# A change to a kernel

A Trainium2 kernel in raw Bass. Each change is traced through the code before it is run; then its result is given, and at the end why.

## The inputs

From the reference program:

~~~python
kernel_name = 'mk_cond_seq_d2_seqx_r8_4e81e3'
~~~

The reference program's inputs, by name, type and shape:

~~~text
x: float32 [2, 512, 144]
cond_1152: float32 [2, 144]
L0_cond_w_adaln: float32 [144, 864]
L0_cond_b_adaln: float32 [864]
L0_cond_w_qkv: float32 [144, 432]
L0_cond_b_qkv: float32 [432]
L0_cond_w_proj: float32 [144, 144]
L0_cond_b_proj: float32 [144]
L0_cond_w_gate: float32 [144, 4]
L0_cond_w1: float32 [4, 144, 576]
L0_cond_b1: float32 [4, 576]
L0_cond_w2: float32 [4, 576, 144]
L0_cond_b2: float32 [4, 144]
L1_cond_w_qkv: float32 [144, 432]
L1_cond_b_qkv: float32 [432]
L1_cond_w_proj: float32 [144, 144]
L1_cond_b_proj: float32 [144]
L1_cond_w_fc1: float32 [144, 576]
L1_cond_b_fc1: float32 [576]
L1_cond_w_fc2: float32 [576, 144]
L1_cond_b_fc2: float32 [144]
L1_cond_w_ada: float32 [144, 864]
L1_cond_b_ada: float32 [864]
~~~

## The kernel

This version passes the check below. Parts that the changes do not touch are left out, as marked.

~~~python
from contextlib import ExitStack
import concourse.bass as bass
from concourse import mybir
F32 = mybir.dt.float32
BF16 = mybir.dt.bfloat16
I32 = mybir.dt.int32
ALU = mybir.AluOpType
ACT = mybir.ActivationFunctionType
AX = mybir.AxisListType
P = 128
B, N, C = 2, 512, 144
NT = N // P
NH, HD = 16, 9
CR = C - P
E, HID = 4, 4 * C
CH = E * HID // P
E2 = E // 2
CHH = CH // 2
CH1 = -(-HID // P)
QKV = 3 + NT // 2
L = 2
EPS = 1e-6
SCALE = HD ** -0.5
PARTS = 3
PAIRS = PARTS * PARTS * HD
MROW = 96
MPARTS = 2
SROWS = MROW + MPARTS
G = 4
HG = NH // G
UNIT_LEAD = 6
OW = 32
STACK = {0: ((0, 2), (16, 1), (32, 0)), 1: ((49, 1), (65, 0)), 2: ((82, 0),)}
BIAS_ROWS = (48, 81, 98)
ROWS = 99
MASK1, MASK2 = 49, 82
WCOLS = {}
_at = 0
for _name, _n in (("qkv0", 3 * C), ("proj0", C), ("gate", E), ("w1", E * HID),
                  ("qkv1", 3 * C), ("proj1", C), ("fc1", HID)):
    WCOLS[_name] = (_at, _n)
    _at += _n
WN = _at
def schedule():
    s = [("ada", 0, 0), ("ln", 0, 0), ("ada", 0, 1), ("ada", 0, 2), ("turn", 0, 0, "a"), ("ln", 0, 1),
         ("qkv", 0, 0, 0, QKV), ("turn", 0, 1, "a"), ("ada", 1, 0), ("ada", 1, 1), ("qkv", 0, 1, 0, QKV), ("ada", 1, 2)]
    s += [("max", 0, u) for u in range(UNIT_LEAD)]
    for l in range(L):
        n0 = B * l
        after = {(4, 3): [("osplit", l, 0)], (5, 0): [("turn", l, 0, "a")], (5, 2): [("proj", l, 0), ("ln", l, 2)],
                 (7, 0): [("turn", l, 0, "b")]}
        if l == 0:
            after[7, 1] = [("gate", 0)]
        else:
            after[0, 3] = [("turn", l, 1, "a")]
            after[1, 0] = [("qkv", l, 1, 0, 1)]
            after[1, 1] = [("qkv", l, 1, 1, 2)]
            after[1, 2] = [("qkv", l, 1, 2, 3)]
            after[1, 3] = [("qkv", l, 1, 3, QKV)]
        for g in range(B * HG):
            for k in range(NT):
                s += [("slot", n0, g, k)] + after.get((g, k), [])
        s += [("tail", n0, 0)]
        if l == 0:
            s += [("tail", n0, 1), ("tail", n0, 2), ("osplit", l, 1), ("fc1", 0, 0, 0, CHH),
                  ("turn", l, 1, "a"), ("fc2", 0, 0, 0, 0, NT), ("proj", l, 1), ("ln", l, 3), ("fc2", 0, 0, 1, 0, NT),
                  ("fc1", 0, 1, 0, CHH), ("turn", l, 1, "b"), ("fc2", 0, 1, 0, 0, NT), ("gate", 1), ("fc2", 0, 1, 1, 0, NT),
                  ("ln", 1, 0), ("fc1", 1, 0, 0, CHH), ("turn", 1, 0, "a"), ("fc2", 1, 0, 0, 0, NT), ("qkv", 1, 0, 0, QKV),
                  ("fc2", 1, 0, 1, 0, NT)]
            s += [("fc1", 1, 1, 0, 5), ("max", B, 0), ("fc1", 1, 1, 5, 7), ("max", B, 1), ("fc1", 1, 1, 7, CHH)]
            for j in range(2 * NT):
                s += [("max", B, 2 + j // 2, j % 2 * NT // 2, (j % 2 + 1) * NT // 2),
                      ("fc2", 1, 1, j // NT, j % NT, j % NT + 1)]
            s += [("ln", 1, 1)]
            s += [("max", B, u) for u in range(6, UNIT_LEAD)]
        else:
            s += [("tail", n0, 1), ("tail", n0, 2), ("osplit", l, 1), ("mlp1", 0, 0, 0, 3), ("turn", l, 1, "a"),
                  ("proj", l, 1), ("ln", l, 3), ("mlp1", 0, 0, 3, CH1), ("mlp2", 0), ("turn", l, 1, "b"), ("mlp1", 1, 0, 0, CH1), ("mlp2", 1)]
    return s
SCHED = schedule()
LATE0, LATE1 = 10, 6
PIECES = (((0, G), (G, NH)), tuple((h, h + G) for h in range(0, NH, G)))
PIECES_AT = (((0, 1), (0, 3), (1, 1), (1, 3)), ((2, 0), (2, 1), (2, 3), (3, 1)))
def pieces_after(stage):
    if stage[0] == "qkv" and stage[2] == 0 and stage[4] == QKV:
        return [(B * stage[1], piece) for piece in range(len(PIECES[0]))]
    if stage[0] == "slot" and stage[2:] in PIECES_AT[stage[1] // B]:
        return [(stage[1] + 1, PIECES_AT[stage[1] // B].index(stage[2:]))]
    return []
def unit_of(stage):
    u = stage[2] if stage[0] == "max" else NT * stage[2] + stage[3] + UNIT_LEAD if stage[0] == "slot" else None
    return u if u is not None and u < B * NH else None
def tiles_of(stage):
    return stage[3:5] if stage[0] == "max" and len(stage) > 3 else (0, NT)
def turns_pair(stage):
    if stage[0] not in ("max", "slot") or tiles_of(stage)[1] < NT:
        return None
    u = stage[2] if stage[0] == "max" else NT * stage[2] + stage[3] + UNIT_LEAD
    return (NH * stage[1] + u) // 2 - 1 if u % 2 == 0 and 2 <= u <= B * NH else None
def finishes(stage):
    if stage[0] == "slot" and stage[2]:
        return stage[2] - 1, stage[3]
    if stage[0] == "tail":
        return B * HG - 1, stage[2]
    return None, None
def banks_used(stage):
    kind, s, t = stage[0], 0, 0
    if kind == "ada":
        t = B if stage[1:] == (0, 0) else 1
    elif kind == "turn":
        t = 2
    elif kind == "qkv":
        t = stage[4] - stage[3]
    elif kind == "proj":
        s = NT // 2
    elif kind == "gate":
        s = 1
    elif kind in ("fc1", "mlp1"):
        t = stage[4] - stage[3]
    elif kind == "fc2":
        s = stage[5] - stage[4]
    elif kind == "mlp2":
        s = NT
    if kind == "slot":
        t += G
    u = unit_of(stage)
    if u is not None:
        s += tiles_of(stage)[1] - tiles_of(stage)[0]
    if turns_pair(stage) is not None:
        t += 1
    if finishes(stage)[1] == 2:
        s += 1
    return s, t
S_AT, T_AT = [0], [0]
for _stage in SCHED:
    _s, _t = banks_used(_stage)
    S_AT.append(S_AT[-1] + _s)
    T_AT.append(T_AT[-1] + _t)
WHERE = {}
for _i, _stage in enumerate(SCHED):
    WHERE[_stage] = _i
PAIR_STAGE = [i for i, stage in enumerate(SCHED) if turns_pair(stage) is not None]
def pair_turned(pair):
    return T_AT[PAIR_STAGE[pair] + 1]
def tile_used(i):
    _, l, b, buf = SCHED[i]
    if buf == "b":
        return max(j for j, s in enumerate(SCHED)
                   if j > i and (s[:2] == ("fc1" if l == 0 else "mlp1", b)))
    first = min(j for j, s in enumerate(SCHED) if j > i and s[0] in ("qkv", "proj"))
    return max(j for j, s in enumerate(SCHED) if s[:3] == SCHED[first][:3])
BACK_STAGE = [i for i, stage in enumerate(SCHED) if finishes(stage)[1] == 2]
def turned_back(gn):
    return S_AT[BACK_STAGE[gn] + 1]
def scores_ended(n):
    n0, b = n - n % B, n % B
    return T_AT[WHERE[("slot", n0, HG * (b + 1) - 1, NT - 1)]] + G
def hidden_parts(e):
    lo, parts = (e % E2) * HID, []
    while lo < (e % E2 + 1) * HID:
        hi = min((lo // P + 1) * P, (e % E2 + 1) * HID)
        parts.append((lo // P, lo % P, lo % P + hi - lo))
        lo = hi
    return parts
def added_before(i):
    same = [j for j in range(i) if SCHED[j][0] == "fc2" and SCHED[j][1] == SCHED[i][1] and
            SCHED[j][4] < SCHED[i][5] and SCHED[i][4] < SCHED[j][5]]
    return same[-1] + 1 if same else i
def turned_at(i):
    kind, b = SCHED[i][0], SCHED[i][2 if SCHED[i][0] in ("qkv", "proj") else 1]
    buf = "a" if kind in ("qkv", "proj") else "b"
    return T_AT[max(j for j in range(i) if SCHED[j][0] == "turn" and SCHED[j][2:] == (b, buf)) + 1]
def hidden_made(i, c):
    for j in range(i - 1, -1, -1):
        if SCHED[j][0] in ("fc1", "mlp1") and SCHED[j][3] <= c < SCHED[j][4]:
            return T_AT[j] + c - SCHED[j][3] + 1
def build(nc, t, out):
    ctx = ExitStack()
    with ctx:
        def sb(name, shape, dt=F32):
            return ctx.enter_context(nc.sbuf_tensor(name, shape, dt))
        def sem(name):
            return ctx.enter_context(nc.semaphore(name))
        banks = [ctx.enter_context(nc.psum_tensor(f"bank{i}", [P, 512], F32)) for i in range(8)]
        S_BANKS, T_BANKS, O_BANKS = banks[0:3], banks[3:6], banks[6:8]
        NS, NTB = len(S_BANKS), len(T_BANKS)
        qk_dram = nc.dram_tensor("qk_parts", (B * L, 2, PARTS, HD * NH, N), BF16, kind="Internal").ap()
        mod_dram = nc.dram_tensor("modulation", (L, 3, B, 2, C), F32, kind="Internal").ap()
# ... lines 189 to 193 left out
        before = sb("before", [P, E, E])
# ... lines 195 to 201 left out
        wfc1 = sb("wfc1", [P, HID])
        wfc2 = sb("wfc2", [P, CH1, C])
        wstk = sb("wstk", [ROWS, WN], BF16)
        b2bc = sb("b2bc", [P, E, C])
# ... lines 206 to 231 left out
        rec = sb("rec", [P, NT, G])
        big = sb("big", [P, CHH * N])
        hmid = big[:, :].rearrange("p (c n) -> p c n", n=N)
        wraw = big[0:ROWS, 0:WN]
        qkf, qkp = [], []
        for place in (prob, prob, prob, big):
            qkf.append(place[:, 0:3 * N].rearrange("p (c n) -> p c n", c=3))
            qkp.append(place[:, 3 * N:3 * N + 9 * N // 2].bitcast(BF16)
                       .rearrange("p (c i n) -> p c i n", c=3, i=PARTS))
        stats = sb("stats", [P, B, NT, 6])
# ... lines 242 to 261 left out
        ld_raw = [sem("ld_raw0"), sem("ld_raw1")]
        ld_w = [sem(f"ld_w{l}") for l in range(L)]
        c_ready = sem("c_ready")
        buf_ready = sem("buf_ready")
        v_ready = [sem(f"v_ready{b}") for b in range(B)]
        s_full, s_free = sem("s_full"), sem("s_free")
        t_full, t_free = sem("t_full"), sem("t_free")
        silu_exp = sem("silu_exp")
        silu_done = sem("silu_done")
        mod_out = sem("mod_out")
        mod_in = [[sem(f"mod_in{l}{part}") for part in range(3)] for l in range(L)]
        w_split = sem("w_split")
        w_ready = sem("w_ready")
        pool_step = sem("pool_step")
# ... lines 276 to 289 left out
        dve_step = sem("dve_step")
# ... lines 291 to 293 left out
        def _(sp):
            def row(v):
                return v.rearrange("(a n) -> a n", a=1)
# ... lines 297 to 307 left out
            late = [(mod_in[l][part], mod[l][:, :, 2 * part:2 * part + 2, :], mod_dram[l, part].partition_broadcast(P))
                    for l, part in ((0, 1), (0, 2))]
            late += [(ld_w[0], wproj[0][:, :], t["L0_cond_w_proj"][0:P]), (ld_w[0], wgate[:, :], t["L0_cond_w_gate"][0:P])]
            late += [(ld_w[0], w1[:, e * HID:(e + 1) * HID], t["L0_cond_w1"][e, 0:P, :]) for e in range(E)]
            for k in range(0, CH, CH // 3):
                late.append((ld_w[0], w2[:, k * C:(k + CH // 3) * C].rearrange("p (k c) -> p k c", c=C),
                             w2f[:, k:k + CH // 3, :]))
            late += [(ld_w[0], b2bc[:, :, :], t["L0_cond_b2"].partition_broadcast(P)),
                     (ld_w[1], wqkv[1][:, :], t["L1_cond_w_qkv"][0:P]),
                     (ld_w[1], wproj[1][:, :], t["L1_cond_w_proj"][0:P]),
                     (ld_w[1], wfc1[:, :], t["L1_cond_w_fc1"][0:P]),
                     (ld_w[1], wfc2[:, 0:full, :], t["L1_cond_w_fc2"][0:full * P].rearrange("(k p) c -> p k c", p=P)),
                     (ld_w[1], wfc2[0:HID - full * P, full, :], t["L1_cond_w_fc2"][full * P:HID]),
                     (ld_w[1], bfc2[:, :], t["L1_cond_b_fc2"].partition_broadcast(P))]
            late += [(mod_in[1][part], mod[1][:, :, 2 * part:2 * part + 2, :], mod_dram[1, part].partition_broadcast(P))
                     for part in range(3)]
            assert len(late) == LATE0 + LATE1 + 3 * L - 1
            for i, stage in enumerate(SCHED):
                if stage[0] == "qkv":
# ... lines 327 to 373 left out
        def _(pool):
            G_ = nc.gpsimd
            sources = {"qkv0": ("L0_cond_w_qkv", "L0_cond_b_qkv"), "proj0": ("L0_cond_w_proj", "L0_cond_b_proj"),
                       "gate": ("L0_cond_w_gate", None), "w1": ("L0_cond_w1", "L0_cond_b1"),
                       "qkv1": ("L1_cond_w_qkv", "L1_cond_b_qkv"), "proj1": ("L1_cond_w_proj", "L1_cond_b_proj"),
                       "fc1": ("L1_cond_w_fc1", "L1_cond_b_fc1")}
            def load_raw(name):
                done = ld_raw[name != "qkv0"]
# ... lines 382 to 397 left out
            def link(ins):
                step[0] += 1
                ins.then_inc(pool_step, 1)
                pool.wait_ge(pool_step, step[0])
            def split_weights(a, n):
                raw, stk = wraw[:, a:a + n], wstk[:, a:a + n]
                link(G_.tensor_copy(stk, raw))
                link(G_.tensor_scalar(stk, stk, mask1[0:ROWS, 0:1], 0.0, ALU.mult, ALU.add))
                link(G_.tensor_tensor(raw, raw, stk, ALU.add))
                link(G_.tensor_copy(stk, raw))
                link(G_.tensor_scalar(stk, stk, mask2[0:ROWS, 0:1], 0.0, ALU.mult, ALU.add))
                return G_.tensor_tensor(stk, raw, stk, ALU.add)
# ... lines 410 to 425 left out
            pool.wait_ge(ld_raw[0], 16 * 6)
            split_weights(*WCOLS["qkv0"]).then_inc(w_split, 1)
            pool.wait_ge(w_split, 1)
            pair_of_ones = 0x3F803F80
            for b in range(B):
# ... lines 431 to 441 left out
            pool.wait_ge(ld_raw[1], 16 * (5 * 3 + 3 * E + 5 * 3))
            for k, (name, last) in enumerate((("proj0", "gate"), ("w1", "w1"), ("qkv1", "fc1"))):
                a = WCOLS[name][0]
                split_weights(a, sum(WCOLS[last]) - a).then_inc(w_split, 1)
        @block.vector
        def _(dve):
            V = nc.vector
            step = [0]
            def link(ins):
                step[0] += 1
                ins.then_inc(dve_step, 1)
                dve.wait_ge(dve_step, step[0])
            def take(at):
                dve.wait_ge(s_full, at + 1)
                return S_BANKS[at % NS]
            turn_stages = [i for i, stage in enumerate(SCHED) if stage[0] == "turn"]
            prepared = [0]
            def natural_free():
                if prepared[0]:
                    dve.wait_ge(t_full, T_AT[turn_stages[prepared[0] - 1] + 1])
                prepared[0] += 1
            def split_stack(src):
                col = {part: [r for rows in STACK.values() for r, q in rows if q == part] for part in range(PARTS)}
                at = {part: [stN[:, :, r:r + CR] for r in rows] for part, rows in col.items()}
                yield V.tensor_copy(at[0][0], src)
                V.tensor_copy(at[0][1], at[0][0]).then_inc(main_ready, 1)
                V.tensor_copy(at[0][2], at[0][0])
                yield V.tensor_tensor(rest[:, :, :], src, at[0][0], ALU.subtract)
                yield V.tensor_copy(at[1][0], rest[:, :, :])
                yield V.tensor_copy(at[1][1], at[1][0])
                V.tensor_tensor(at[2][0], rest[:, :, :], at[1][0], ALU.subtract).then_inc(nat_ready, 1)
            def heads_innermost(l):
                a = WCOLS[f"qkv{l}"][0]
                for src, dst in ((wqkv[l][:, :], wqk[l][:, :]), (wstk[:, a:a + 3 * C], wqk_stk[l][:, :])):
                    for w in range(2):
                        ins = V.tensor_copy(dst[:, w * P:(w + 1) * P].rearrange("p (d h) -> p d h", h=NH),
                                      src[:, w * C:(w + 1) * C].rearrange("p (h d) -> p d h", d=HD)[:, 0:HD - 1, :])
                    ins = V.tensor_copy(dst[:, 2 * P:2 * C], src[:, HD - 1:2 * C:HD])
                ins.then_inc(w_ready, 1)
# ... lines 481 to 490 left out
                def centre(tiles):
                    for k in tiles:
                        ins = V.scalar_tensor_tensor(hN[:, k, :], x[:, b, k, :], mv[:, b, k, 0:1],
                                                     mod[l][:, b, scale, :], ALU.subtract, ALU.mult)
                    return ins
# ... lines 496 to 501 left out
                        centre([newton])
                    yield V.tensor_tensor(nw[:, bs, 0, :], r, r, ALU.mult)
                    if amid and newton == 1:
                        centre([3])
                    yield V.scalar_tensor_tensor(nw[:, bs, 1, :], nw[:, bs, 0, :], -0.5, var[:, bs, :],
                                                 ALU.mult, ALU.mult)
                    yield V.scalar_tensor_tensor(r, nw[:, bs, 1, :], 1.5, r, ALU.add, ALU.mult)
                if not amid:
                    dve.wait_ge(t_free, T_AT[WHERE[("ada", 0, 0)] + 1])
                    yield centre(range(NT))
                yield from norm_end(l, b, shift)
            def norm_end(l, b, shift):
                for k in range(NT):
                    ins = V.scalar_tensor_tensor(hN[:, k, :], hN[:, k, :], rs[:, b, k:k + 1], mod[l][:, b, shift, :],
                                                 ALU.mult, ALU.add)
                yield ins
                yield from split_stack(hN[:, :, P:C])
            def norm_again(l, b, shift, scale):
                natural_free()
                for k in range(NT):
                    ins = V.scalar_tensor_tensor(hN[:, k, :], x[:, b, k, :], mv[:, b, k, 0:1], mod[l][:, b, scale, :],
                                                 ALU.subtract, ALU.mult)
                yield ins
                yield from norm_end(l, b, shift)
            waiting = []
            def advance():
                while waiting:
                    gen, last = waiting[0]
                    if last is not None:
                        dve.wait_ge(dve_step, last)
                    ins = next(gen, None)
                    if ins is not None:
                        step[0] += 1
                        ins.then_inc(dve_step, 1)
                        waiting[0] = (gen, step[0])
                        return
                    waiting.pop(0)
            def finish():
                while waiting:
                    advance()
            def run(gen):
                finish()
                waiting.append((gen, None))
                finish()
            def split_max_first(pair, s_at):
                if pair >= 2:
                    dve.wait_ge(t_full, pair_turned(pair - 2))
                dve.wait_ge(s_free, s_at)
                V.tensor_copy(mpart[:, pair % 2, 0, :], nmax[:, pair % 2, :]).then_inc(m_first, 1)
            def split_max_second(pair):
                dve.wait_ge(m_first, pair + 1)
                V.tensor_tensor(mpart[:, pair % 2, 1, :], nmax[:, pair % 2, :], mpart[:, pair % 2, 0, :],
                                ALU.subtract).then_inc(m_split, 1)
            def gate_rows(l, b, gate, tiles):
                return mod[l][:, b, gate, :].unsqueeze(1).to_broadcast([P, tiles, C])
            def split_chunk(n, c, copied):
                rows = (P, P, 2 * NH)[c]
                f, q = qkf[n][0:rows, c, :], qkp[n]
                dve.wait_ge(t_free, copied)
                yield V.tensor_tensor(f, f, q[0:rows, c, 0, :], ALU.subtract)
                yield V.tensor_copy(q[0:rows, c, 1, :], f)
                V.tensor_tensor(q[0:rows, c, 2, :], f, q[0:rows, c, 1, :], ALU.subtract).then_inc(qk_split, 1)
            def add_experts(b):
                yield V.tensor_tensor(y[:, :, :], y[:, :, :], gate_rows(0, b, 5, NT), ALU.mult)
                yield V.tensor_tensor(x[:, b], x[:, b], y[:, :, :], ALU.add)
            def add_mlp(b):
                yield V.tensor_tensor(y[:, :, :], y[:, :, :], gate_rows(1, b, 5, NT), ALU.mult)
                V.tensor_tensor(x[:, b], x[:, b], y[:, :, :], ALU.add).then_inc(x_ready, 1)
            for r in BIAS_ROWS:
                V.memset(stN[:, :, r:r + 1], 1.0)
            V.memset(ones[:, :], 1.0)
            V.memset(siluBr[:, :, :], 1.0)
            link(V.memset(Va[0][:, :, :, :], 0.0))
            V.memset(Va[0][:, :, :, HD:HD + 1], 1.0).then_inc(v_ready[0], 1)
            for i, stage in enumerate(SCHED):
                kind, s_at = stage[0], S_AT[i]
                if kind == "ada":
                    if stage[1:] == (0, 0):
                        dve.wait_ge(silu_exp, 2)
                        V.tensor_scalar(ex[:, :], ex[:, :], 1.0, None, ALU.add)
                        link(V.tensor_scalar(exr[:, :], exr[:, :], 1.0, None, ALU.add))
                        V.reciprocal(ex[:, :], ex[:, :])
                        link(V.reciprocal(exr[:, :], exr[:, :]))
                        V.tensor_tensor(cT[:, :], cT[:, :], ex[:, :], ALU.mult)
                        link(V.tensor_tensor(cTr[:, :], cTr[:, :], exr[:, :], ALU.mult))
                        for b in range(B):
                            V.tensor_scalar(siluB[:, b, :], ones[:, :], cT[:, b:b + 1], None, ALU.mult)
                            ins = V.tensor_scalar(siluBr[0:CR, b, :], ones[0:CR, :], cTr[:, b:b + 1], None, ALU.mult)
                        ins.then_inc(silu_done, 1)
                elif kind == "ln":
                    _, l, which = stage
                    b = which % B
                    for part in range(3):
                        if l or which >= B and part:
                            dve.wait_ge(mod_in[l][part], 16)
                    at = 3 * (which // B)
                    if stage == ("ln", 0, 0):
                        for c in range(B):
                            dve.wait_ge(ld_x[c], 16)
                        waiting.append((norm(slice(0, B), l, b, at, at + 1, amid=False), None))
                    elif stage == ("ln", 0, 1):
                        waiting.append((norm_again(l, b, at, at + 1), None))
                    else:
                        waiting.append((norm(slice(b, b + 1), l, b, at, at + 1), None))
                elif kind == "turn":
                    finish()
                    if prepared[0] == 1:
                        dve.wait_ge(ld_qkv, 16)
                        dve.wait_ge(w_split, 1)
                        heads_innermost(0)
                elif kind == "qkv":
                    _, l, b, first, last = stage
                    n = B * l + b
                    chunks = [c for c in range(3) if first <= c < last]
                    if n == B * L - 1:
                        for c in chunks:
                            waiting.append((split_chunk(n, c, T_AT[i] + c - first + 1), None))
                        continue
                    finish()
                    steps = [split_chunk(n, c, T_AT[i] + c + 1) for c in chunks]
                    made = [0] * 3
                    for part in range(PARTS):
                        for c in chunks:
                            if part:
                                dve.wait_ge(dve_step, made[c])
                            ins = next(steps[c], None)
                            if ins is not None:
                                step[0] += 1
                                ins.then_inc(dve_step, 1)
                                made[c] = step[0]
                elif kind == "osplit":
                    _, l, b = stage
                    finish()
                    natural_free()
                    run(split_stack(oN[b][:, :, P:C]))
                elif kind == "proj":
                    _, l, b = stage
                    dve.wait_ge(mod_in[l][1], 16)
                    for k in range(NT // 2):
                        bank = take(s_at + k)
                        V.tensor_tensor(attn[:, 2 * k:2 * k + 2, :], bank[:, 0:2 * C].rearrange("p (t c) -> p t c", t=2),
                                        gate_rows(l, b, 2, 2), ALU.mult).then_inc(s_free, 1)
                    dve.wait_ge(s_free, s_at + NT // 2)
                    link(V.tensor_tensor(x[:, b], x[:, b], attn[:, :, :], ALU.add))
                elif kind == "gate":
                    b = stage[1]
                    bank = take(s_at)
                    V.tensor_copy(lg[:, :, :], bank[:, 0:NT * E].rearrange("p (t e) -> p t e", e=E)).then_inc(s_free, 1)
                    dve.wait_ge(s_free, s_at + 1)
                    me = lg[:, :, :].unsqueeze(3).to_broadcast([P, NT, E, E])
                    other = lg[:, :, :].unsqueeze(2).to_broadcast([P, NT, E, E])
                    V.tensor_tensor(cmp[:, 0], other, me, ALU.is_gt)
                    V.tensor_tensor(cmp[:, 1], other, me, ALU.is_equal)
                    link(V.tensor_reduce(gmax[:, :], lg[:, :, :], AX.X, ALU.max))
                    V.tensor_tensor(lg[:, :, :], lg[:, :, :], gmax[:, :].unsqueeze(2).to_broadcast([P, NT, E]),
                                    ALU.subtract).then_inc(logit_ready, 1)
                    early = before[:, :, :].unsqueeze(1).to_broadcast([P, NT, E, E])
                    link(V.tensor_tensor(cmp[:, 1], cmp[:, 1], early, ALU.mult))
                    link(V.tensor_tensor(cmp[:, 0], cmp[:, 0], cmp[:, 1], ALU.add))
                    link(V.tensor_reduce(rank[:, :, :], cmp[:, 0], AX.X, ALU.add))
                    dve.wait_ge(gate_exp, b + 1)
                    link(V.scalar_tensor_tensor(gex[:, :, :], rank[:, :, :], 2.0, gex[:, :, :], ALU.is_lt, ALU.mult))
                    link(V.tensor_reduce(gsum[:, :], gex[:, :, :], AX.X, ALU.add))
                    link(V.reciprocal(gsum[:, :], gsum[:, :]))
                    V.tensor_tensor(cw[b][:, :, :], gex[:, :, :], gsum[:, :].unsqueeze(2).to_broadcast([P, NT, E]),
                                    ALU.mult).then_inc(cw_ready, 1)
                elif stage == ("fc1", 0, 1, 0, CHH):
                    dve.wait_ge(ld_w[1], 16 * LATE1)
                    dve.wait_ge(w_split, 4)
                    heads_innermost(1)
                elif kind == "fc2":
                    _, b, half, e2, lo, hi = stage
                    if half == 0 and e2 == 0 and lo == 0:
                        dve.wait_ge(cw_ready, b + 1)
                        dve.wait_ge(ld_w[0], 16 * LATE0)
                        finish()
                        for e in range(E):
                            for k in range(NT):
                                if e == 0:
                                    ins = V.tensor_scalar(y[:, k, :], b2bc[:, 0, :], cw[b][:, k, 0:1], None, ALU.mult)
                                else:
                                    ins = V.scalar_tensor_tensor(y[:, k, :], b2bc[:, e, :], cw[b][:, k, e:e + 1],
                                                                 y[:, k, :], ALU.mult, ALU.add)
                            link(ins)
                    e = E2 * half + e2
                    dve.wait_ge(s_free, S_AT[added_before(i)])
                    for k in range(lo, hi):
                        bank = take(s_at + k - lo)
                        V.scalar_tensor_tensor(y[:, k, :], bank[:, 0:C], cw[b][:, k, e:e + 1], y[:, k, :],
                                               ALU.mult, ALU.add).then_inc(s_free, 1)
                        for _ in range(3):
                            advance()
                    dve.wait_ge(s_free, S_AT[i + 1])
                    if half and e2 and hi == NT:
                        waiting.append((add_experts(b), None))
                elif kind == "mlp2":
                    b = stage[1]
                    if b:
                        finish()
                        dve.wait_ge(x_ready, b)
                    for k in range(NT):
                        bank = take(s_at + k)
                        V.tensor_tensor(y[:, k, :], bank[:, 0:C], bfc2[:, :], ALU.add).then_inc(s_free, 1)
                        if b < B - 1:
                            for _ in range(4):
                                advance()
                        elif k % 2:
                            pair = slice(k - 1, k + 1)
                            dve.wait_ge(s_free, s_at + k + 1)
                            link(V.tensor_tensor(y[:, pair, :], y[:, pair, :], gate_rows(1, b, 5, 2), ALU.mult))
                            V.tensor_tensor(x[:, b, pair, :], x[:, b, pair, :], y[:, pair, :],
                                            ALU.add).then_inc(x_ready, 1)
                    if b < B - 1:
                        waiting.append((add_mlp(b), None))
                u = unit_of(stage)
                if u is not None:
                    pair, odd = (NH * stage[1] + u) // 2, u % 2
                    half = pair % 2
                    for k in range(*tiles_of(stage)):
                        bank = take(s_at + k - tiles_of(stage)[0])
                        V.tensor_reduce(nmax[:, half, odd * NT + k:odd * NT + k + 1], bank[:, :], AX.X, ALU.max,
                                        negate=True).then_inc(s_free, 1)
                        if k == 0 and not odd and u:
                            split_max_first(pair - 1, s_at)
                        elif k == 1 and not odd and u:
                            split_max_second(pair - 1)
                        else:
                            advance()
                            if stage[1] and u < B * NH // 2:
                                advance()
                if turns_pair(stage) is not None and u is None:
                    split_max_first(turns_pair(stage), s_at)
                    split_max_second(turns_pair(stage))
                g, k = finishes(stage)
                if k == 1 and kind == "tail":
                    gn = HG * stage[1] + g
                    dve.wait_ge(p_used, NT * (gn + 1))
                    dve.wait_ge(s_full, turned_back(gn - 2))
                    V.tensor_copy(oT[:, gn % 2, :], O_BANKS[gn % 2][:, :]).then_inc(o_copied, 1)
                if k == 2:
                    b, hg = g // HG, g % HG
                    at = S_AT[i + 1] - 1
                    o = take(at)[:, :].rearrange("p (t g w) -> p t g w", t=NT, g=G)
                    link(V.reciprocal(rec[:, :, :], o[:, :, :, HD]))
                    dst = oN[b][:, :, hg * G * HD:(hg + 1) * G * HD].rearrange("p t (g d) -> p t g d", d=HD)
                    V.tensor_tensor(dst, o[:, :, :, 0:HD], rec[:, :, :].unsqueeze(3).to_broadcast([P, NT, G, HD]),
                                    ALU.mult).then_inc(s_free, 1)
                    dve.wait_ge(s_free, at + 1)
        @block.scalar
        def _(act):
            A = nc.scalar
            last_use = {}
            def take(at):
                act.wait_ge(t_full, at + 1)
                return T_BANKS[at % NTB]
            act.dma_start(cT[:, :], t["cond_1152"][:, 0:P].rearrange("b c -> c b"),
                          allow_slow_non_contiguous=True).then_inc(ld_c, 16)
            act.dma_start(cTr[:, :], t["cond_1152"][:, P:C].rearrange("b c -> c b"),
                          allow_slow_non_contiguous=True).then_inc(ld_c, 16)
            for i, stage in enumerate(SCHED):
                kind, t_at = stage[0], T_AT[i]
                if kind == "ada":
                    _, l, part = stage
                    if stage[1:] == (0, 0):
                        act.wait_ge(ld_c, 32)
                        A.activation(ex[:, :], cT[:, :], ACT.Exp, scale=-1.0).then_inc(silu_exp, 1)
                        A.activation(exr[:, :], cTr[:, :], ACT.Exp, scale=-1.0).then_inc(silu_exp, 1)
                    for j in range(B if stage[1:] == (0, 0) else 1):
                        bank = take(t_at + j)
                        for r in range(2):
                            bias = 1.0 if 2 * part + r in (1, 4) else 0.0
                            cols = slice(r * C, (r + 1) * C)
                            if stage[1:] == (0, 0):
                                ins = A.activation(mod[0][:, j, r, :], bank[:, cols], ACT.Copy, bias=bias)
                            else:
                                ins = A.activation(mod_row[l, part][:, r, :], bank[0:B, cols], ACT.Copy, bias=bias)
                        ins.then_inc(t_free, 1)
                elif kind == "turn":
                    _, l, b, buf = stage
                    key = buf if buf == "a" else (buf, b)
                    if key in last_use:
                        j = last_use[key]
                        if SCHED[j][0] == "proj":
                            act.wait_ge(s_full, S_AT[j + 1])
                        else:
                            act.wait_ge(t_full, T_AT[j + 1])
# ... lines 788 to 791 left out
                    A.activation(hS[buf][b][:, :], bank[0:ROWS, 0:N // 2].bitcast(BF16), ACT.Copy).then_inc(t_free, 1)
                elif kind == "qkv":
                    _, l, b, first, last = stage
                    n = B * l + b
# ... lines 796 to 799 left out
                    if n == B + 1 and first == 0:
                        act.wait_ge(s_full, S_AT[WHERE[("fc2", 1, 1, 1, NT - 1, NT)] + 1])
                    for c in range(first, last):
                        bank = take(t_at + c - first)
# ... lines 804 to 808 left out
                        if c == 3 and n < B:
                            act.wait_ge(v_ready[n], 1)
                        elif c == 3:
                            act.wait_ge(p_used, NT * HG * (n - 1))
                        k = c - 3
                        A.activation(Va[b][:, 2 * k:2 * k + 2, :, 0:HD],
                                     bank[:, 0:2 * C].rearrange("p (t h d) -> p t h d", t=2, d=HD),
                                     ACT.Copy).then_inc(t_free, 1)
                elif kind == "gate":
                    b = stage[1]
                    act.wait_ge(logit_ready, b + 1)
                    if b:
                        act.wait_ge(cw_ready, b)
                    A.activation(gex[:, :, :], lg[:, :, :], ACT.Exp).then_inc(gate_exp, 1)
                elif kind in ("fc1", "mlp1"):
                    lo, hi = stage[3:5]
                    prev = [j for j in range(i) if SCHED[j][0] in ("fc2", "mlp2")]
                    if prev and lo == 0:
                        act.wait_ge(s_full, S_AT[prev[-1] + 1])
                    if stage[:2] == ("mlp1", 0) and lo == 0:
                        act.wait_ge(qk_out[B * L - 1], 4 * 16)
                    if kind == "fc1" and stage[1:] == (0, 0, 0, CHH):
                        act.wait_ge(w_split, 4)
                    for c in range(lo, hi):
                        rows = P if kind == "fc1" else min(P, HID - c * P)
                        bank = take(t_at + c - lo)
                        A.activation(hmid[0:rows, c, :], bank[0:rows, :], ACT.Gelu_apprx_tanh).then_inc(t_free, 1)
                if kind == "slot":
                    _, n0, g, k = stage
                    done = NT * (HG * n0 + g) + k
                    if g == 0 and k == 0:
                        act.wait_ge(qk_out[1 if n0 == 0 else B], 4 * 16)
                    for j in range(G):
                        bank = take(t_at + j)
# ... lines 843 to 865 left out
        def _(pe):
            M = nc.tensor
            turns = [0]
            from_attention = set()
            def fill_s(at):
                if at >= NS:
                    pe.wait_ge(s_free, at - NS + 1)
                return S_BANKS[at % NS]
            def fill_t(at):
                if at >= NTB:
                    pe.wait_ge(t_free, at - NTB + 1)
                return T_BANKS[at % NTB]
            def stacked(name, lo, hi):
                a, _ = WCOLS[name]
                return wstk[:, a + lo:a + hi]
            def second(n0, g, k):
                gn = HG * n0 + g
                b, h0 = g // HG, G * (g % HG)
                if k == 0 and gn >= 2:
                    pe.wait_ge(o_copied, gn - 1)
                pe.wait_ge(t_free, T_AT[WHERE[("slot", n0, g, k)]] + G)
                for j in range(G):
                    ins = M.matmul(O_BANKS[gn % 2][OW * j:OW * (j + 1), :], Va[b][:, k, h0 + j, :],
                                   probs[:, k % 2, j, :], start=(k == 0), stop=(k == NT - 1), skip_group_check=True)
                ins.then_inc(p_used, 1)
            for i, stage in enumerate(SCHED):
                kind, s_at, t_at = stage[0], S_AT[i], T_AT[i]
                if kind == "ada":
                    _, l, part = stage
# ... lines 895 to 900 left out
                    for j, (rows, main, others) in enumerate(outs):
                        bank = fill_t(t_at + j)
                        M.matmul(bank[0:rows, 0:2 * C], main, wada[l][:, cols], start=True, stop=False)
                        M.matmul(bank[0:rows, 0:2 * C], others, wadar[l][:, cols], start=False, stop=True)\
                            .then_inc(t_full, 1)
                elif kind == "turn":
                    _, l, b, buf = stage
                    turns[0] += 1
# ... lines 909 to 921 left out
                    ins.then_inc(t_full, 1)
                elif kind == "qkv":
                    _, l, b, first, last = stage
                    h, s = hT["a"][b], hS["a"][b]
                    turned = turned_at(i)
                    pe.wait_ge(t_free, turned - 1)
                    pe.wait_ge(w_ready, 1 + l)
                    pe.wait_ge(*((ld_qkv, 16) if l == 0 else (ld_w[1], 16 * LATE1)))
                    for c, lo, cols in ((0, 0, P), (1, P, P), (2, 2 * P, 2 * NH)):
                        if first <= c < last:
# ... lines 932 to 936 left out
                    for k2 in range(max(first - 3, 0), last - 3):
# ... lines 938 to 944 left out
                        ins.then_inc(t_full, 1)
                elif kind == "proj":
                    _, l, b = stage
                    h, s = hT["a"][b], hS["a"][b]
                    turned = turned_at(i)
                    pe.wait_ge(t_free, turned - 1)
                    pe.wait_ge(w_split, 2 if l == 0 else 4)
                    pe.wait_ge(ld_w[l], 16 * (LATE1 if l else LATE0))
                    for k2 in range(NT // 2):
                        bank = fill_s(s_at + k2)
                        for k in range(2):
                            at = slice((2 * k2 + k) * P, (2 * k2 + k + 1) * P)
                            M.matmul(bank[:, k * C:(k + 1) * C], h[:, at], wproj[l][:, :], start=True, stop=False)
                            if k2 == 0 and k == 0:
                                pe.wait_ge(t_free, turned)
                            ins = M.matmul(bank[:, k * C:(k + 1) * C], s[:, at], stacked(f"proj{l}", 0, C),
                                           start=False, stop=True)
                        ins.then_inc(s_full, 1)
                elif kind == "gate":
                    b = stage[1]
                    h, s = hT["b"][b], hS["b"][b]
# ... lines 966 to 972 left out
                    ins.then_inc(s_full, 1)
                elif kind in ("fc1", "mlp1"):
                    b = stage[1]
                    h, s = hT["b"][b], hS["b"][b]
                    name, w, base = ("w1", w1, CHH * stage[2]) if kind == "fc1" else ("fc1", wfc1, 0)
                    first, last = stage[3:5]
                    pe.wait_ge(w_split, 3 if kind == "fc1" else 4)
                    turned = turned_at(i)
                    pe.wait_ge(t_free, turned - 1)
                    for c in range(first, last):
                        rows = P if kind == "fc1" else min(P, HID - c * P)
                        lo = (base + c) * P
                        bank = fill_t(t_at + c - first)
# ... lines 986 to 988 left out
                        M.matmul(bank[0:rows, :], stacked(name, lo, lo + rows), s[:, :], start=False, stop=True)\
                            .then_inc(t_full, 1)
                elif kind in ("fc2", "mlp2"):
                    b = stage[1]
                    first, last = stage[4:6] if kind == "fc2" else (0, NT)
                    for k in range(first, last):
# ... lines 995 to 997 left out
                            else:
                                parts = [(c, 0, min(P, HID - c * P)) for c in range(CH1)]
                            for c, lo, hi in parts:
                                if k == first:
                                    pe.wait_ge(t_free, hidden_made(i, c))
                                if kind == "fc2":
                                    chunk = CHH * stage[2] + c
                                    w = w2[lo:hi, chunk * C:(chunk + 1) * C]
                                else:
# ... lines 1007 to 1012 left out
                for k4 in range(NT):
# ... lines 1014 to 1022 left out
                    if kind == "slot":
                        _, n0, g, k = stage
                        b, h0 = g // HG, G * (g % HG)
                        if k == 0 and k4 % 2 == 0:
                            pair = (NH * n0 + G * g + k4) // 2
                            pe.wait_ge(m_in[pair % 4], 16 * (pair // 4 + 1))
                        bank = fill_t(t_at + k4)
                        M.matmul(bank[:, :], Ks[b][0:SROWS, h0 + k4, k * P:(k + 1) * P], Qs[b][0:SROWS, h0 + k4, :],
                                 start=True, stop=True).then_inc(t_full, 1)
                if kind == "slot" and (g or k):
                    second(n0, *((g, k - 1) if k else (g - 1, NT - 1)))
                if kind == "tail" and stage[2] == 0:
                    second(stage[1], B * HG - 1, NT - 1)
                pair = turns_pair(stage)
# ... lines 1037 to 1042 left out
                if k == 2:
                    gn = HG * stage[1] + g
                    pe.wait_ge(o_copied, gn + 1)
                    bank = fill_s(S_AT[i + 1] - 1)
                    for q in range(NT):
                        ins = M.transpose(bank[:, q * P:(q + 1) * P], oT[:, gn % 2, q * P:(q + 1) * P], ident[:, :])
                    ins.then_inc(s_full, 1)
def kernel(**inputs):
# ... lines 1051 to 1056 left out
    for name, value in inputs.items():
        a = _np.ascontiguousarray(value)
        arrays[f"in_{name}_dram"] = a
        args[name] = nc.dram_tensor(f"in_{name}_dram", a.shape, _mybir.dt.from_np(a.dtype),
                                    kind="ExternalInput").ap()
    out = nc.dram_tensor("out_0_dram", (B, N, C), F32, kind="ExternalOutput").ap()
# ... lines 1063 to 1066 left out
~~~

## The check

Each version is built for the chip and then run in the instruction-level simulator with its race detector on. The run must end, and the outputs must be finite and agree with the reference within bounds. A version can fail by a data race, a semaphore race, a deadlock, NaN or inf, wrong values, a read of memory that it has not written, or a refusal by the build. The simulator fills memory that was never written with NaN and refuses most reads of bytes that still belong to an earlier tile.

## Change 1, to the kernel above

~~~diff
--- before.py
+++ after.py
@@ -74,8 +74,8 @@
             s += [("ln", 1, 1)]
             s += [("max", B, u) for u in range(6, UNIT_LEAD)]
         else:
-            s += [("tail", n0, 1), ("tail", n0, 2), ("osplit", l, 1), ("mlp1", 0, 0, 0, 3), ("turn", l, 1, "a"),
-                  ("proj", l, 1), ("ln", l, 3), ("mlp1", 0, 0, 3, CH1), ("mlp2", 0), ("turn", l, 1, "b"), ("mlp1", 1, 0, 0, CH1), ("mlp2", 1)]
+            s += [("tail", n0, 1), ("tail", n0, 2), ("osplit", l, 1), ("mlp1", 0, 0, 0, 2), ("turn", l, 1, "a"),
+                  ("proj", l, 1), ("ln", l, 3), ("mlp1", 0, 0, 2, CH1), ("mlp2", 0), ("turn", l, 1, "b"), ("mlp1", 1, 0, 0, CH1), ("mlp2", 1)]
     return s
 SCHED = schedule()
 LATE0, LATE1 = 10, 6
@@ -564,7 +564,8 @@
             def add_experts(b):
                 yield V.tensor_tensor(y[:, :, :], y[:, :, :], gate_rows(0, b, 5, NT), ALU.mult)
                 yield V.tensor_tensor(x[:, b], x[:, b], y[:, :, :], ALU.add)
-            def add_mlp(b):
+            def add_mlp(b, read):
+                dve.wait_ge(s_free, read)
                 yield V.tensor_tensor(y[:, :, :], y[:, :, :], gate_rows(1, b, 5, NT), ALU.mult)
                 V.tensor_tensor(x[:, b], x[:, b], y[:, :, :], ALU.add).then_inc(x_ready, 1)
             for r in BIAS_ROWS:
@@ -665,10 +666,12 @@
                     link(V.reciprocal(gsum[:, :], gsum[:, :]))
                     V.tensor_tensor(cw[b][:, :, :], gex[:, :, :], gsum[:, :].unsqueeze(2).to_broadcast([P, NT, E]),
                                     ALU.mult).then_inc(cw_ready, 1)
-                elif stage == ("fc1", 0, 1, 0, CHH):
-                    dve.wait_ge(ld_w[1], 16 * LATE1)
-                    dve.wait_ge(w_split, 4)
-                    heads_innermost(1)
+                elif kind in ("fc1", "mlp1"):
+                    finish()
+                    if stage == ("fc1", 0, 1, 0, CHH):
+                        dve.wait_ge(ld_w[1], 16 * LATE1)
+                        dve.wait_ge(w_split, 4)
+                        heads_innermost(1)
                 elif kind == "fc2":
                     _, b, half, e2, lo, hi = stage
                     if half == 0 and e2 == 0 and lo == 0:
@@ -712,7 +715,7 @@
                             V.tensor_tensor(x[:, b, pair, :], x[:, b, pair, :], y[:, pair, :],
                                             ALU.add).then_inc(x_ready, 1)
                     if b < B - 1:
-                        waiting.append((add_mlp(b), None))
+                        waiting.append((add_mlp(b, S_AT[i + 1]), None))
                 u = unit_of(stage)
                 if u is not None:
                     pair, odd = (NH * stage[1] + u) // 2, u % 2
~~~

### Trace

1. The diff, hunk by hunk.
 - `schedule()`, layer 1: `("mlp1", 0, 0, 0, 3)` becomes `("mlp1", 0, 0, 0, 2)` and `("mlp1", 0, 0, 3, CH1)` becomes `("mlp1", 0, 0, 2, CH1)`. This touches T_AT, the T banks, `hmid`, `t_full` and `t_free`.
 - `add_mlp(b, read)` gains `dve.wait_ge(s_free, read)` ahead of its first access to `y`.
 - The vector branch for `("fc1", 0, 1, 0, CHH)` widens to every fc1 and mlp1 stage. It calls `finish()` first, and the `heads_innermost(1)` part sits under an inner test.
 - The append passes `S_AT[i + 1]` as `read`.

2. Chunk counts. HID = 576, so CH1 = 5. The old split was chunks 0..2 and 3..4; the new one is 0..1 and 2..4. `banks_used` gives t = `stage[4] - stage[3]`, so 2 and 3, again 5 in all. Call the T count before the first part T. That part uses uses T, T+1. The turn (two banks) uses T+2, T+3. The second part uses T+4..T+6, and the count ends at T+7 as before. Only the turn and chunk 2 move. PE's `fill_t` and ACT's `take` both index by `t_at + ...` modulo 3, so the bank pairing follows the schedule on both sides.

3. Does `mlp2` for b = 0 wait for the right gelu? `hidden_made(i, c)` walks backwards to a stage with `SCHED[j][3] <= c < SCHED[j][4]`. For c = 0 it passes the part (2,5) and finds (0,2), giving T+1. For c = 1 it gives T+2. For c = 2 it finds (2,5) at T+4 and gives T+5; c = 4 gives T+7. ACT increments `t_free` once per bank in that order, so each value marks the right chunk.

4. Does the ACT side keep its guards on `hmid`? The waits on `s_full` and on `qk_out[B * L - 1]` fire on `lo == 0`, which the first part still has. The second part, with lo = 2, follows on the same queue, so the wait precedes it. PE reads `hT["b"][0]` in both parts; `turned_at` picks the last `("turn", .., 0, "b")`, at (7,0) of layer 1, for both. `tile_used` for that turn takes the max over `s[:2] == ("mlp1", 0)`, which is still the second part. No printed line names the literal tuple with 3. Lines 986 to 988 and 788 to 791 are left out, and the printed indices around them are all formulas.

5. Does the widened `elif` capture a stage that another branch handled? fc1 and mlp1 stages matched no other branch in the vector loop; `unit_of`, `turns_pair` and `finishes` return nothing for them. `fc2` and `mlp2` are compared separately. The only fc1 stage that ran code still runs it, after `finish()`.

6. What does each new `finish()` drain, and can it block?
 - `fc1 0,0,0`: follows `osplit`, whose `run` ends in `finish()`; nothing is queued.
 - `fc1 0,1,0`: the norm from `("ln", 0, 3)` is drained before `heads_innermost(1)`.
 - `fc1 1,0,0`: `add_experts(0)` and the norm from `("ln", 1, 0)` are drained; the next stage is a turn that would have drained them.
 - `fc1 1,1,0,5` and `1,1,5,7` and `1,1,7,CHH`: `qkv` of n = 2 ends its chunks itself, `fc2 1,0,1` has half = 0 so it queues nothing, and `max` queues nothing.
 - `mlp1 0,0,0,2`: after `osplit`, nothing queued.
 - `mlp1 0,0,2,5`: the norm from `("ln", 1, 3)` is drained.
 - `mlp1 1,0,0,5`: after a turn, nothing queued.

7. Can the two moved norms deadlock? Norm's opening is partly left out. The printed `natural_free` waits for `t_full` of the preceding turn in prepared order. For `("ln", 0, 3)` that is `("turn", 0, 1, "a")`; for `("ln", 1, 3)` it is `("turn", 1, 1, "a")`. Both turns come before the `proj` whose banks the vector engine has already taken, so PE has issued them. Their `stN` source comes from the earlier `osplit` split. While the norm runs, PE can go on through mlp1, whose T banks ACT frees, and then into mlp2, where `fill_s` lets three S banks fill before it waits for the vector engine. ACT's waits in mlp1 are on PE and on DMAs, none on a later vector step. The cycle does not close. The `natural_free` calls keep their order, so `prepared` pairs with the same turns.

8. Which orderings did the old interleaving supply that are now gone? Previously the norm steps ran among the `mlp2` adds, and their `dve_step` waits fell between the writes `V.tensor_tensor(y[:, k, :], bank[:, 0:C], bfc2...)` and `add_mlp`. Now `waiting` is empty during `mlp2` of b = 0, all `advance()` calls do nothing, and `add_mlp` is the first thing run at `("turn", 1, 1, "b")`. Its first instruction reads all of `y`. The Trainium skill (VectorE page) states that the DRAIN does not make a same-engine read after write safe, so a wait or an explicit drain is needed. Is one there? `dve.wait_ge(s_free, read)` stands before the yield, with read = `S_AT[i + 1]`. Every one of the four writes of `y` carries `then_inc(s_free, 1)`.

9. Is `read` reached exactly by those writes? `mlp2` has s = NT = 4, so S_AT[i+1] = S_AT[i] + 4, and the vector engine increments `s_free` once per S bank. All increments of `s_free` in printed code are on this one engine, in S order; `proj` counts two, `finishes` one, `unit_of` one per tile. The wait needs all earlier increments including the fourth write, and none from later stages. So it neither passes early nor hangs. As the waits elsewhere (`dve.wait_ge(s_free, s_at + NT // 2)`) use the same scheme, the new one introduces no second incrementer. The variable `i` is evaluated at the append, not when the generator runs, so a later value cannot slip in.

10. After `add_mlp`: its second instruction follows `waiting[0] = (gen, step[0])` and the `dve_step` wait, so the multiply is complete before the add reads `y`. The final add increments `x_ready`; `mlp2` of b = 1 does `finish()` and `dve.wait_ge(x_ready, b)` before overwriting `y`. That write-after-read is closed.

11. Does the first `mlp2` write of `y` still follow earlier readers? The last ones are in `add_experts(1)`. Its second step is yielded, so `advance()` waits on its `dve_step` before popping the generator, many stages back. For layer 0, `fc2` orders `y` by its own `dve.wait_ge(s_free, S_AT[added_before(i)])` and a closing `S_AT[i + 1]` wait, so the drained norm there is not needed for order. `add_experts` starts after that closing wait.

12. Does draining earlier let the norm read an unfinished `x`? `proj` ends with `link(V.tensor_tensor(x[:, b], ...))`, complete before `ln` queues. For `("ln", 1, 0)`, `add_experts(0)` is popped only after its last step's wait. `hN`/`stN` overwrites are behind `natural_free` as before. `heads_innermost(1)` writes `wqk[1]` and `wqk_stk[1]`, disjoint from norm buffers, and its waits on `ld_w[1]` and `w_split` are unchanged.

13. Weighing. No operand, buffer or memory size changes, so the build has nothing new to refuse on the printed lines. The riskiest new access is the read of `y` by `add_mlp` once no norm steps separate it from the `mlp2` writes; `dve.wait_ge(s_free, read)` with `S_AT[i + 1]` closes it. The drained norms wait only on turns already issued. What remains is the left-out part of `norm` and the hidden lines. The forecast is a pass.

Verdict before the run: it passes the check (chance of passing: 92 in 100).

### Result

The version passed the check.

## Why change 1 passed

A near version failed with a data race:

~~~text
RaceCondition: Single-core race (core 0)
READ(y) without proper synchronization with prior op WRITE(y) which is DVE instruction #821, but this READ is only synchronized with DVE instructions through #820.
Prior Instruction I-1994 : DVE TensorTensor wait:S[s_full]>=316 out=[dt.float32@y_set+144:[[576, 128], [1, 144]]] in=[dt.float32@bank0_set:[[512, 128], [1, 144]], dt.float32@bfc2_set:[[144, 128], [1, 144]]] op=AluOpType.add  update:S[s_free]++1
Current Instruction I-1999 : DVE TensorTensor out=[dt.float32@y_set:[[576, 128], [1, 576]]] in=[dt.float32@y_set:[[576, 128], [1, 576]], dt.float32@mod1_set+720:[[1728, 128], [0, 4], [1, 144]]] op=AluOpType.mult  update:S[dve_step]++1
~~~

From that version to this one:

~~~diff
--- before.py
+++ after.py
@@ -75,6 +75,6 @@
             s += [("max", B, u) for u in range(6, UNIT_LEAD)]
         else:
-            s += [("tail", n0, 1), ("tail", n0, 2), ("osplit", l, 1), ("mlp1", 0, 0, 0, 3), ("turn", l, 1, "a"),
-                  ("proj", l, 1), ("ln", l, 3), ("mlp1", 0, 0, 3, CH1), ("mlp2", 0), ("turn", l, 1, "b"), ("mlp1", 1, 0, 0, CH1), ("mlp2", 1)]
+            s += [("tail", n0, 1), ("tail", n0, 2), ("osplit", l, 1), ("mlp1", 0, 0, 0, 2), ("turn", l, 1, "a"),
+                  ("proj", l, 1), ("ln", l, 3), ("mlp1", 0, 0, 2, CH1), ("mlp2", 0), ("turn", l, 1, "b"), ("mlp1", 1, 0, 0, CH1), ("mlp2", 1)]
     return s
 SCHED = schedule()
@@ -565,5 +565,6 @@
                 yield V.tensor_tensor(y[:, :, :], y[:, :, :], gate_rows(0, b, 5, NT), ALU.mult)
                 yield V.tensor_tensor(x[:, b], x[:, b], y[:, :, :], ALU.add)
-            def add_mlp(b):
+            def add_mlp(b, read):
+                dve.wait_ge(s_free, read)
                 yield V.tensor_tensor(y[:, :, :], y[:, :, :], gate_rows(1, b, 5, NT), ALU.mult)
                 V.tensor_tensor(x[:, b], x[:, b], y[:, :, :], ALU.add).then_inc(x_ready, 1)
@@ -715,5 +716,5 @@
                                             ALU.add).then_inc(x_ready, 1)
                     if b < B - 1:
-                        waiting.append((add_mlp(b), None))
+                        waiting.append((add_mlp(b, S_AT[i + 1]), None))
                 u = unit_of(stage)
                 if u is not None:
~~~

The weakest place is the full read of `y` in `add_mlp`. The new `finish()` at `("mlp1", 0, 0, 2, CH1)` empties `waiting`, so the `advance()` calls in `mlp2` of b = 0 do nothing and `add_mlp` follows the four `y` writes directly.

The near version shows this, with its `finish()` at `("mlp1", 0, 0, 3, CH1)`; the other split moves only T banks and leaves the S indices as they are. I-1999, the multiply over all 576 columns of `y`, raced with I-1994, which wrote `y` from column 144 (k = 1), and was "only synchronized with DVE instructions through #820". With `S[s_full]>=316`, k = 1 uses S index 315 (bank 315 % 3 = 0), so the stage covers 314 to 317. Cover through #820 likely came by way of the PE: filling index 317 needs `s_free` at 315, the k = 0 write, and the vector engine then waits on that bank.

Here `dve.wait_ge(s_free, read)` with `S_AT[i + 1]` = 318 waits for all four writes, each of which increments `s_free`. The deciding rule is that a vector read of an earlier vector write needs a semaphore wait or an explicit drain; program order and, as the Trainium skill's VectorE page says, the per-op DRAIN do not suffice.

In the kernel before the change, the queued norm was likely the cover: its steps, issued after the last write, were waited on through `dve_step` before `add_mlp` began. Behaviour on a chip: not run.

The trace in hindsight. The forecast was right. Step 8 decided it, finding that the drained norm had supplied the order and that `dve.wait_ge(s_free, read)` replaces it; step 9 counted that wait correctly (four increments, no later ones). The near version's message confirms the hazard. Step 7 rests partly on the left-out opening of `norm`, and step 4 on unseen lines around the `turn` and `mlp1` stages; the pass settles in the simulator that neither the moved drains nor the new split deadlocks or gives wrong values.

To carry over. When a change drains queued work earlier, check which later accesses relied on that work's semaphore waits for order, and that an explicit wait with the exact count now covers every write they read.
